# Graph-attention kernel: two PSUM banks for the projection prologue, an earlier output schedule, and reordered PE and DVE work at batch boundaries

A Trainium2 kernel in raw Bass, reviewed for correctness before it was run.

## The reference

~~~python
import numpy as np
import jax
import jax.numpy as jnp
def _softmax(x, axis=-1):
    return jax.nn.softmax(x, axis=axis)
def _gelu(x):
    return jax.nn.gelu(x, approximate=True)
def _silu(x):
    return jax.nn.silu(x)
def _sigmoid(x):
    return jax.nn.sigmoid(x)
def _layernorm(x, axis=-1, eps=1e-5):
    m = jnp.mean(x, axis=axis, keepdims=True)
    v = jnp.var(x, axis=axis, keepdims=True)
    return (x - m) / jnp.sqrt(v + eps)
def _scatter_add(tgt, idx, src, axis=0):
    return tgt.at[idx].add(src)
def _segment_sum(src, seg, n):
    return jax.ops.segment_sum(src, seg, n)
kernel_name = 'mk_adj_preln_d1_adj_256_011546'
def setup_inputs(seed: int = 0):
    np.random.seed(seed)
    _w = jnp.asarray
    def _rec_inputs():
        import jax
        import jax.numpy as jnp
        _gk = jax.random.key(seed)
        x = -0.0005207 + 1.001 * jax.random.normal(jax.random.fold_in(_gk, 1), (8, 2048, 256), jnp.float32)
        _a = jax.random.bernoulli(jax.random.fold_in(_gk, 2), 0.00195312, (8, 2048, 2048))
        adj = _a.astype(jnp.int32)
        return x, adj
    x, adj = _rec_inputs()
    def _L0_gnn_setup():
        import jax, jax.numpy as jnp
        import numpy as np
        ALPHA = 0.2
        MASK_FILL = -9000000000000000.0
        key = jax.random.key(seed)
        k1, k2, k3, k4 = jax.random.split(key, 4)
        bs, N, fin, fout = (4, 2048, 256, 256)
        h = jax.random.normal(k1, (bs, N, fin), dtype=jnp.float32)
        attn_mask = jax.random.randint(k2, (bs, N, N), 0, 2, dtype=jnp.int32)
        W = jax.random.normal(k3, (fin, fout), dtype=jnp.float32) * 0.0884
        a = jax.random.normal(k4, (2 * fout, 1), dtype=jnp.float32) * 0.105
        return {'h': h, 'attn_mask': attn_mask, 'W': W, 'a': a}
    _L0_gnn_all = _L0_gnn_setup()
    _L0_gnn_in = {k: v for k, v in _L0_gnn_all.items() if k in ('W', 'a', )}
    del _L0_gnn_all
    return {
        "x": x,
        "adj": adj,
        "L0_gnn_W": _L0_gnn_in["W"],
        "L0_gnn_a": _L0_gnn_in["a"],
    }
def reference(x, adj, L0_gnn_W, L0_gnn_a):
    import jax
    import jax.numpy as jnp
    def _L0_gnn_ref(h, attn_mask, W, a):
        import jax, jax.numpy as jnp
        import numpy as np
        ALPHA = 0.2
        MASK_FILL = -9000000000000000.0
        fout = W.shape[1]
        Wh = jnp.einsum('bnf,fo->bno', h, W)
        a1 = a[:fout, 0]
        a2 = a[fout:, 0]
        f1 = Wh @ a1
        f2 = Wh @ a2
        e = f1[:, :, None] + f2[:, None, :]
        e = jnp.where(e >= 0, e, ALPHA * e)
        attention = jnp.where(attn_mask > 0, e, MASK_FILL)
        attention = jax.nn.softmax(attention, axis=1)
        h_prime = jnp.einsum('bij,bjo->bio', attention, Wh)
        return jax.nn.elu(h_prime)
    h = jnp.maximum(_layernorm(x, axis=-1), 0.0)
    x = x + _L0_gnn_ref(h, adj, L0_gnn_W, L0_gnn_a)
    return x
_drawn_inputs = setup_inputs
def setup_inputs(seed=0):
    import zlib
    import numpy as np
    out = dict(_drawn_inputs(seed))
    spreads = {}
    factors = {}
    for name, (base, spread) in spreads.items():
        noise = np.random.default_rng([zlib.crc32(name.encode()), seed]).standard_normal(out[name].shape)
        drawn = base * np.exp(spread * noise) if base else spread * noise
        out[name] = jnp.asarray(drawn.astype(out[name].dtype))
    for name, factor in factors.items():
        out[name] = (out[name] * factor).astype(out[name].dtype)
    return out
~~~

## The kernel before

This version passed the check below.

~~~python
from contextlib import ExitStack
from math import log
import concourse.bass as bass
from concourse import mybir
ALU = mybir.AluOpType
ACT = mybir.ActivationFunctionType
AX_X = mybir.AxisListType.X
F32 = mybir.dt.float32
F16 = mybir.dt.float16
BF16 = mybir.dt.bfloat16
I32 = mybir.dt.int32
ABSMAX = bass.bass_isa.ReduceOp.absmax
P = 128
ALPHA = 0.2
EPS = 1e-5
NOT_AN_EDGE = 2.0 ** 56
P_BITS = 14
W_TOP = 16.0
def graph_attention(nc, x, adj, W, a, out):
    B, N, F = x.shape
    FO = W.shape[1]
    C = N // P
    HALF = N // 2
    NB = HALF // P
    G = C // 2
    KC = F // P
    FW = FO + 2
    R = 4
    RY = 8
    assert F == FO == 256 and C == 16 and NB == 8 and G == 8
    with ExitStack() as ctx:
        def sb(name, shape, dt):
            return ctx.enter_context(nc.sbuf_tensor(name, shape, dt))
        def psum(name, shape, dt):
            return ctx.enter_context(nc.psum_tensor(name, shape, dt))
        def sem(name):
            return ctx.enter_context(nc.semaphore(name))
        raw = sb("raw", [P, 2, C, P], I32)
        neg = sb("neg", [P, 2, C, P], BF16)
        f1_row = sb("f1_row", [P, N], F32)
        f1_row_leaky = sb("f1_row_leaky", [P, N], F32)
        prob = sb("prob", [P, 2, N], F32)
        direct = sb("direct", [P, 2, 2, HALF], F16)
        stored = sb("stored", [P, 2, G, 2, HALF], F16)
        wh = sb("wh", [P, C, FO], F32)
        v = sb("v", [P, C, 2, FO], F16)
        part = sb("part", [P, NB, FO], F32)
        z_direct = sb("z_direct", [P, NB, FO], F32)
        z_st = sb("z_st", [P, R, FO], F32)
        elu = sb("elu", [P, R, FO], F32)
        x_in = sb("x_in", [P, 2, F], F32)
        y = sb("y", [P, RY, FO], F32)
        xn = sb("xn", [P, 2, F], F32)
        h_t = sb("h_t", [P, 2, 2, KC, P], F16)
        f12 = sb("f12", [P, C, 2], F32)
        ident = sb("ident", [P, P], F32)
        ident_b = sb("ident_b", [P, P], BF16)
        w_flat, w_abs, a_flat, a_abs = (prob[:, 0, i * 512:(i + 1) * 512] for i in range(4))
        w_nat = w_flat.rearrange("p (k o) -> p k o", k=KC)
        a_row = a_flat.rearrange("p (s o) -> p s o", s=2)
        w_cat = prob[:, 1, 0:KC * FW].rearrange("p (k o) -> p k o", k=KC)
        w_hi = sb("w_hi", [P, KC, FW], F16)
        w_lo = sb("w_lo", [P, KC, FW], F16)
        tops = sb("tops", [P, 8], F32)
        stats = sb("stats", [P, 2, 6], F32)
        mv = sb("mv", [P, 2, 2], F32)
        var_eps = sb("var_eps", [P, 2], F32)
        rstd = sb("rstd", [P, 2], F32)
        offset = sb("offset", [P, 2], F32)
        minus_half = sb("minus_half", [P, 1], F32)
        top = sb("top", [P, 2, 2], F32)
        shift = sb("shift", [P, 2], F32)
        total = sb("total", [P, 2], F32)
        inv_total = sb("inv_total", [P, 2], F32)
        acc = psum("acc", [P, NB, FO], F32)
        acc_st = psum("acc_st", [P, 512], F32)
        tp = psum("tp", [P, 2, 512], F32)
        pre = psum("pre", [P, 512], F32)
        tp_b = [tp[:, h, :].bitcast(BF16) for h in range(2)]
        raw_in = [sem(f"raw_in{i}") for i in range(2)]
        x_in_s = [sem(f"x_in_s{i}") for i in range(2)]
        x_res_in = [sem(f"x_res_in{i}") for i in range(RY)]
        y_out = [sem(f"y_out{i}") for i in range(RY)]
        w_in = sem("w_in")
        ident_0 = sem("ident_0")
        ident_f = sem("ident_f")
        ident_ready = sem("ident_ready")
        const_ready = sem("const_ready")
        set_v = sem("set_v")
        w_max = sem("w_max")
        w_max_all = sem("w_max_all")
        w_ready = sem("w_ready")
        neg_ready = sem("neg_ready")
        tp_ready = sem("tp_ready")
        half_ready = sem("half_ready")
        row_scores = sem("row_scores")
        shift_ready = sem("shift_ready")
        prob_ready = sem("prob_ready")
        hi_direct = sem("hi_direct")
        hi_stored = sem("hi_stored")
        lo_direct = sem("lo_direct")
        lo_stored = sem("lo_stored")
        inv_ready = sem("inv_ready")
        v_hi = sem("v_hi")
        v_ready = sem("v_ready")
        direct_done = sem("direct_done")
        stored_done = sem("stored_done")
        part_ready = sem("part_ready")
        z_stored = sem("z_stored")
        z_direct_ready = sem("z_direct_ready")
        z_relu = sem("z_relu")
        z_exp = sem("z_exp")
        elu_ready = sem("elu_ready")
        y_ready = sem("y_ready")
        stats_s = sem("stats_s")
        mv_s = sem("mv_s")
        var_s = sem("var_s")
        rstd_s = sem("rstd_s")
        offset_s = sem("offset_s")
        xn_ready = sem("xn_ready")
        xt_ready = sem("xt_ready")
        ht_hi = sem("ht_hi")
        ht_ready = sem("ht_ready")
        wh_ps = sem("wh_ps")
        f_ready = sem("f_ready")
        wh_ready = sem("wh_ready")
        f1_piece = sem("f1_piece")
        f1_row_ready = sem("f1_row_ready")
        f1_leaky = sem("f1_leaky")
        passed_dve = sem("passed_dve")
        passed_sp = sem("passed_sp")
        k_out = tops[:, 5:6]
        k_f = tops[:, 6:7]
        LAST = B * C - 1
        def walk(eng, step):
            for j in range(-1, C):
                step(-1, j, -C + j)
            for j in range(C - 1):
                step(0, j, j)
            with eng.Fori(1, B - 1) as b:
                for j in range(-1, C - 1):
                    step(b, j, C + j)
            for j in range(-1, C):
                step(B - 1, j, LAST + 1 - C + j)
            for j in range(C):
                step(B, j, LAST + 1 + j)
        def chunk(s):
            return 0 <= s <= LAST
        def wait(eng, sem, count):
            if not isinstance(count, int) or count > 0:
                eng.wait_ge(sem, count)
        BEGUN = {**{q + 1: [q] for q in range(7)}, 8: [7, 8], 9: [9, 10], 10: [11], 11: [12], 12: [13], 13: [14, 15]}
        STORES = {j: BEGUN.get(j - 2, []) for j in range(-1, C)}
        STORES[C - 2] = BEGUN[C - 4] + BEGUN[C - 3]
        STORES[C - 1] = []
        def begun(j, s):
            return BEGUN.get(j, []) if s >= C else []
        def output_rows(b, i):
            r = (NB + i if i < NB else i - NB) * P
            return b - 1, slice(r, r + P)
        def h_prime(i):
            return z_st[:, i % R, :] if i < NB else z_direct[:, i - NB, :]
        block = ctx.enter_context(nc.Block())
        @block.sync
        def _(sp):
            sp.dma_start(w_nat, W.rearrange("(k p) o -> p k o", p=P)).then_inc(w_in, 16)
            sp.dma_start(a_flat,
                         a.rearrange("o one -> one o").to_broadcast([P, 2 * FO])).then_inc(w_in, 16)
            def step(b, j, s):
                t = C * b + j
                if chunk(s + 17):
                    wait(sp, xn_ready, t + 16)
                    c = j + 17
                    sp.dma_start(x_in[:, c % 2, :], x[b + c // C, c % C * P:(c % C + 1) * P, :]
                                 ).then_inc(x_in_s[c % 2], 16)
                if chunk(s + 2):
                    wait(sp, neg_ready, t + 1)
                    c = j + 2
                    sp.dma_start(raw[:, c % 2], adj[b + c // C].rearrange("(c p) j -> p c j", p=P)[
                        :, :, c % C * P:(c % C + 1) * P]).then_inc(raw_in[c % 2], 16)
                for i in begun(j, s):
                    sp.wait_ge(y_out[i % RY], 16 * (C // RY * (b - 1) + i // RY + 1))
                    sp.sem_inc(passed_sp, 1)
                    bo, rows = output_rows(b, i)
                    sp.dma_start(y[:, i % RY, :], x[bo, rows, :]).then_inc(x_res_in[i % RY], 16)
                for i in STORES[j] if s >= C else []:
                    sp.wait_ge(y_ready, C * (b - 1) + i + 1)
                    bo, rows = output_rows(b, i)
                    sp.dma_start(out[bo, rows, :], y[:, i % RY, :]).then_inc(y_out[i % RY], 16)
            for i in range(RY):
                sp.sem_inc(y_out[i], 16)
            walk(sp, step)
            for i in range(RY):
                sp.wait_ge(y_out[i], 16 * (C // RY * B + 1))
        @block.tensor
        def _(pe):
            def step(b, j, s):
                t = C * b + j
                def make_wh():
                    pe.wait_ge(ht_ready, t + 16)
                    if s == -15:
                        pe.wait_ge(w_ready, 1)
                    h = h_t[:, (j + 15) % 2]
                    terms = [(h_hilo, w, k) for h_hilo, w in ((0, w_hi), (0, w_lo), (1, w_hi)) for k in range(KC)]
                    for m, (part_h, w, k) in enumerate(terms):
                        last = nc.tensor.matmul(pre[:, 0:FW], h[:, part_h, k, :], w[:, k, :],
                                                start=(m == 0), stop=(m == len(terms) - 1))
                    last.then_inc(wh_ps, 1)
                def store_block():
                    ju = (j - 1) % C
                    q = ju % G
                    group = (ju // G + 1) % 2
                    pe.wait_ge(lo_stored, t - 1 - q)
                    if s - 1 > G:
                        if 1 <= ju <= G:
                            pe.wait_ge(z_stored, G * (b + (j - 1) // C - 1) + ju)
                        elif ju == 0:
                            pe.wait_ge(part_ready, G * (b + (j - 1) // C))
                        else:
                            pe.wait_ge(part_ready, G * (b + (j - 1) // C) + ju - G)
                    for c in range(G):
                        p_st = stored[:, group, c]
                        v_c = v[:, group * G + c]
                        rows = slice(q * P, (q + 1) * P)
                        nc.tensor.matmul(acc_st[:, 0:FO], p_st[:, 0, rows], v_c[:, 0, :], start=(c == 0), stop=False)
                        nc.tensor.matmul(acc_st[:, 0:FO], p_st[:, 0, rows], v_c[:, 1, :], start=False, stop=False)
                        last = nc.tensor.matmul(acc_st[:, 0:FO], p_st[:, 1, rows], v_c[:, 0, :], start=False,
                                                stop=(c == G - 1))
                    last.then_inc(stored_done, 1)
                def spread_f1(piece):
                    for m in range(4):
                        last = nc.tensor.matmul(tp[:, piece % 2, m * P:(m + 1) * P],
                                                f12[:, 4 * piece + m, 0:1].to_broadcast([P, P]), ident[:],
                                                start=True, stop=True)
                    last.then_inc(f1_piece, 1)
                if j == 0 and chunk(s):
                    pe.wait_ge(f_ready, t + 12)
                    wait(pe, half_ready, 2 * t)
                    if s == 0:
                        pe.wait_ge(ident_f, 1)
                    spread_f1(0)
                    spread_f1(1)
                if chunk(s + 15) and j == 0:
                    make_wh()
                if j == 0 and chunk(s):
                    pe.wait_ge(f1_row_ready, 4 * b + 1)
                    spread_f1(2)
                if G <= s - 1 <= LAST + G and j == 0:
                    store_block()
                if j == 0 and chunk(s):
                    pe.wait_ge(f_ready, t + 16)
                    pe.wait_ge(f1_row_ready, 4 * b + 2)
                    spread_f1(3)
                if chunk(s):
                    pe.wait_ge(neg_ready, t + 1)
                    if s == 0:
                        pe.wait_ge(ident_ready, 1)
                    for h in range(2):
                        wait(pe, half_ready, 2 * (t - 1) + h + 1)
                        if j == 0:
                            pe.wait_ge(f1_row_ready, 4 * b + 3 + h)
                        for m in range(NB):
                            last = nc.tensor.transpose(tp_b[h][:, m * P:(m + 1) * P], neg[:, j % 2, h * NB + m, :],
                                                       ident_b[:])
                        last.then_inc(tp_ready, 1)
                if G <= s - 1 <= LAST + G and j != 0:
                    store_block()
                if chunk(s + 15) and j != 0:
                    make_wh()
                if chunk(s - 1):
                    ju = (j - 1) % C
                    pe.wait_ge(lo_direct, t)
                    pe.wait_ge(v_ready, t)
                    if ju == 0:
                        wait(pe, z_direct_ready, b + (j - 1) // C)
                    p_d = direct[:, ju % 2]
                    for m in range(NB):
                        rows = slice(m * P, (m + 1) * P)
                        nc.tensor.matmul(acc[:, m, :], p_d[:, 0, rows], v[:, ju, 0, :],
                                         start=(ju == 0 and m % 2 == 0), stop=False, skip_group_check=True)
                        nc.tensor.matmul(acc[:, m, :], p_d[:, 0, rows], v[:, ju, 1, :],
                                         start=False, stop=False, skip_group_check=True)
                        last = nc.tensor.matmul(acc[:, m, :], p_d[:, 1, rows], v[:, ju, 0, :],
                                                start=False, stop=(ju == C - 1), skip_group_check=True)
                    last.then_inc(direct_done, 1)
                if chunk(s + 16):
                    pe.wait_ge(xn_ready, t + 17)
                    wait(pe, wh_ready, t + 16)
                    if s == -16:
                        pe.wait_ge(ident_f, 1)
                    for k in range(KC):
                        last = nc.tensor.transpose(pre[:, k * P:(k + 1) * P], xn[:, j % 2, k * P:(k + 1) * P], ident[:])
                    last.then_inc(xt_ready, 1)
            walk(pe, step)
        @block.scalar
        def _(act):
            def step(b, j, s):
                t = C * b + j
                if chunk(s + 15):
                    act.wait_ge(xt_ready, t + 16)
                    wait(act, wh_ps, t + 14)
                    nc.scalar.activation(h_t[:, (j + 15) % 2, 0].rearrange("p k c -> p (k c)"), pre[:, 0:F], ACT.Relu
                                         ).then_inc(ht_hi, 1)
                def copy_f1(piece):
                    act.wait_ge(f1_piece, 4 * b + piece + 1)
                    nc.scalar.copy(f1_row[:, piece * 512:(piece + 1) * 512], tp[:, piece % 2, :]
                                   ).then_inc(f1_row_ready, 1)
                if j == 0 and chunk(s):
                    copy_f1(0)
                    copy_f1(1)
                for i in begun(j - 1, s):
                    if i >= R:
                        act.wait_ge(y_ready, C * (b - 1) + i - R + 1)
                    if i < NB:
                        act.wait_ge(z_stored, G * (b - 1) + i + 1)
                    nc.scalar.activation(elu[:, i % R, :], h_prime(i), ACT.Relu, scale=-1.0).then_inc(z_relu, 1)
                for i in begun(j - 1, s):
                    act.wait_ge(z_relu, C * (b - 1) + i + 1)
                    nc.scalar.activation(elu[:, i % R, :], elu[:, i % R, :], ACT.Exp, scale=-1.0).then_inc(z_exp, 1)
                if chunk(s - 1):
                    ju = (j - 1) % C
                    act.wait_ge(inv_ready, t)
                    act.wait_ge(wh_ready, t)
                    if ju % G == 0:
                        wait(act, stored_done, t - 1 - G)
                    nc.scalar.activation(v[:, ju, 0, :], wh[:, ju, :], ACT.Copy, scale=inv_total[:, ju % 2:ju % 2 + 1]
                                         ).then_inc(v_hi, 1)
                if j == 0 and chunk(s):
                    copy_f1(2)
                if chunk(s + 16):
                    c = j % 2
                    act.wait_ge(offset_s, t + 17)
                    wait(act, xt_ready, t + 15)
                    nc.scalar.activation(xn[:, c, :], x_in[:, c, :], ACT.Identity, scale=rstd[:, c:c + 1],
                                         bias=offset[:, c:c + 1]).then_inc(xn_ready, 1)
                if j == 0 and chunk(s):
                    copy_f1(3)
                if chunk(s):
                    act.wait_ge(half_ready, 2 * t + 2)
                    act.wait_ge(shift_ready, t + 1)
                    wait(act, inv_ready, t - 1)
                    nc.scalar.activation(prob[:, j % 2, :], prob[:, j % 2, :], ACT.Exp, scale=-1.0,
                                         bias=shift[:, j % 2:j % 2 + 1],
                                         accum_out=total[:, j % 2:j % 2 + 1]).then_inc(prob_ready, 1)
                if chunk(s + 15):
                    act.wait_ge(wh_ps, t + 16)
                    act.wait_ge(f_ready, t + 16)
                    wait(act, v_ready, t)
                    nc.scalar.activation(wh[:, (j + 15) % C, :], pre[:, 0:FO], ACT.Copy, scale=2.0 ** P_BITS
                                         ).then_inc(wh_ready, 1)
                if chunk(s):
                    act.wait_ge(prob_ready, t + 1)
                    wait(act, direct_done, t - 1)
                    nc.scalar.copy(direct[:, j % 2, 0, :], prob[:, j % 2, 0:HALF]).then_inc(hi_direct, 1)
                    if j % G == 0:
                        wait(act, stored_done, t - G)
                    nc.scalar.copy(stored[:, j % C // G, j % G, 0, :], prob[:, j % 2, HALF:N]).then_inc(hi_stored, 1)
                if j == 1 and s >= C:
                    act.wait_ge(direct_done, C * b)
                    nc.scalar.activation(z_direct[:].rearrange("p m o -> p (m o)"), acc[:].rearrange("p m o -> p (m o)"),
                                         ACT.Copy, scale=k_out).then_inc(z_direct_ready, 1)
                if chunk(s - 1) and s - 1 >= G and (j - 1) % C >= G:
                    act.wait_ge(stored_done, t - G)
                    nc.scalar.activation(part[:, (j - 1) % G, :], acc_st[:, 0:FO], ACT.Copy, scale=k_out
                                         ).then_inc(part_ready, 1)
            walk(act, step)
        @block.vector
        def _(dve):
            links = [0]
            def link(ins):
                links[0] += 1
                ins.then_inc(set_v, 1)
                dve.wait_ge(set_v, links[0])
            dve.wait_ge(w_in, 32)
            nc.vector.scalar_tensor_tensor(out=w_abs, in0=w_flat, scalar=-1.0, in1=w_flat, op0=ALU.mult,
                                           op1=ALU.max)
            link(nc.vector.scalar_tensor_tensor(out=a_abs, in0=a_flat, scalar=-1.0, in1=a_flat, op0=ALU.mult,
                                                op1=ALU.max))
            nc.vector.reduce_max(tops[:, 0:1], w_abs, AX_X).then_inc(w_max, 1)
            link(nc.vector.reduce_max(tops[:, 1:2], a_abs, AX_X))
            dve.wait_ge(w_max_all, 1)
            link(nc.vector.tensor_scalar(tops[:, 2:3], tops[:, 1:2], 1e-30, None, ALU.max))
            link(nc.vector.tensor_scalar(tops[:, 3:4], tops[:, 7:8], 1e-30, None, ALU.max))
            link(nc.vector.reciprocal(tops[:, 0:2], tops[:, 2:4]))
            link(nc.vector.tensor_scalar(tops[:, 4:5], tops[:, 1:2], W_TOP, None, ALU.mult))
            link(nc.vector.tensor_scalar(tops[:, 5:6], tops[:, 3:4], 2.0 ** -P_BITS / W_TOP, None, ALU.mult))
            link(nc.vector.tensor_scalar(tops[:, 6:7], tops[:, 3:4], tops[:, 2:3], None, ALU.mult))
            link(nc.vector.tensor_scalar(tops[:, 6:7], tops[:, 6:7], -1.0 / W_TOP, None, ALU.mult))
            link(nc.vector.tensor_scalar(a_flat, a_flat, tops[:, 0:1], None, ALU.mult))
            link(nc.vector.tensor_scalar(w_cat[:, :, 0:FO], w_nat, tops[:, 4:5], None, ALU.mult))
            for k in range(KC):
                for side in range(2):
                    link(nc.vector.tensor_tensor(w_abs[:, 0:FO], w_cat[:, k, 0:FO], a_row[:, side, :], ALU.mult))
                    link(nc.vector.reduce_sum(w_cat[:, k, FO + side:FO + side + 1], w_abs[:, 0:FO], AX_X))
            link(nc.vector.tensor_scalar(w_cat[:, :, FO + 1:FW], w_cat[:, :, FO + 1:FW], 1.0 - ALPHA, None, ALU.mult))
            link(nc.vector.tensor_copy(w_hi[:], w_cat))
            nc.vector.tensor_tensor(w_lo[:], w_cat, w_hi[:], ALU.subtract).then_inc(w_ready, 1)
            def step(b, j, s):
                t = C * b + j
                def take_f():
                    dve.wait_ge(wh_ps, t + 16)
                    nc.vector.tensor_scalar(f12[:, (j + 15) % C, :], pre[:, FO:FW], k_f, None, ALU.mult
                                            ).then_inc(f_ready, 1)
                def split_h():
                    dve.wait_ge(ht_hi, t + 16)
                    nc.vector.scalar_tensor_tensor(out=h_t[:, (j + 15) % 2, 1].rearrange("p k c -> p (k c)"), in0=pre[:, 0:F],
                                                   scalar=0.0, in1=h_t[:, (j + 15) % 2, 0].rearrange("p k c -> p (k c)"),
                                                   op0=ALU.max, op1=ALU.subtract).then_inc(ht_ready, 1)
                def statistics():
                    c = (j + 17) % 2
                    dve.wait_ge(x_in_s[c], 16 * (C // 2 * b + (j + 17) // 2 + 1))
                    wait(dve, offset_s, t + 16)
                    nc.vector.bn_stats(stats[:, c, :], x_in[:, c, :]).then_inc(stats_s, 1)
                def aggregate():
                    c = (j + 17) % 2
                    dve.wait_ge(stats_s, t + 18)
                    dve.sem_inc(passed_dve, 1)
                    nc.vector.bn_aggr(mv[:, c, :], stats[:, c, :]).then_inc(mv_s, 1)
                def add_eps():
                    c = (j + 17) % 2
                    dve.wait_ge(mv_s, t + 18)
                    nc.vector.tensor_scalar(var_eps[:, c:c + 1], mv[:, c, 1:2], EPS, None, ALU.add).then_inc(var_s, 1)
                def make_mask():
                    j1 = j + 1
                    dve.wait_ge(raw_in[j1 % 2], 16 * (C // 2 * b + j1 // 2 + 1))
                    wait(dve, tp_ready, 2 * t)
                    nc.vector.tensor_scalar(neg[:, j1 % 2], raw[:, j1 % 2], 0.0, NOT_AN_EDGE, ALU.is_le, ALU.mult
                                            ).then_inc(neg_ready, 1)
                def split_v():
                    ju = (j - 1) % C
                    dve.wait_ge(v_hi, t)
                    nc.vector.scalar_tensor_tensor(out=v[:, ju, 1, :], in0=wh[:, ju, :],
                                                   scalar=inv_total[:, ju % 2:ju % 2 + 1],
                                                   in1=v[:, ju, 0, :], op0=ALU.mult, op1=ALU.subtract
                                                   ).then_inc(v_ready, 1)
                if chunk(s - 1):
                    dve.wait_ge(prob_ready, t)
                    ju = (j - 1) % 2
                    wait(dve, v_ready, t - 2)
                    nc.vector.reciprocal(inv_total[:, ju:ju + 1], total[:, ju:ju + 1]).then_inc(inv_ready, 1)
                if j == 0:
                    if chunk(s + 15):
                        split_h()
                    if chunk(s + 17):
                        statistics()
                    if chunk(s + 15):
                        take_f()
                    if chunk(s + 17):
                        aggregate()
                    if chunk(s - 1):
                        split_v()
                    if chunk(s + 17):
                        add_eps()
                    if chunk(s + 1):
                        make_mask()
                if chunk(s) and j == 0:
                    dve.wait_ge(f1_row_ready, 4 * (b + 1))
                    nc.vector.tensor_scalar(f1_row_leaky[:], f1_row[:], ALPHA, None, ALU.mult).then_inc(f1_leaky, 1)
                if chunk(s):
                    if j == 0:
                        dve.wait_ge(f1_leaky, b + 1)
                    wait(dve, lo_stored, t - 1)
                    nc.vector.scalar_tensor_tensor(out=prob[:, j % 2, :], in0=f1_row[:], scalar=f12[:, j % C, 1:2],
                                                   in1=f1_row_leaky[:], op0=ALU.add, op1=ALU.min
                                                   ).then_inc(row_scores, 1)
                if chunk(s + 15) and j != 0:
                    split_h()
                if chunk(s):
                    dve.wait_ge(row_scores, t + 1)
                    for h in range(2):
                        half = slice(h * HALF, (h + 1) * HALF)
                        dve.wait_ge(tp_ready, 2 * t + h + 1)
                        dve.sem_inc(passed_dve, 1)
                        nc.vector.tensor_tensor_reduce(
                            out=prob[:, j % 2, half], in0=tp_b[h], in1=prob[:, j % 2, half], scale=1.0, scalar=3.0e38,
                            op0=ALU.add, op1=ALU.min, accum_out=top[:, j % 2, h:h + 1]).then_inc(half_ready, 1)
                if chunk(s - 1) and j != 0:
                    split_v()
                if chunk(s):
                    dve.wait_ge(half_ready, 2 * t + 2)
                    nc.vector.tensor_scalar(shift[:, j % 2:j % 2 + 1], top[:, j % 2, 0:1], top[:, j % 2, 1:2],
                                            P_BITS * log(2.0), ALU.min, ALU.add).then_inc(shift_ready, 1)
                if chunk(s + 17) and j != 0:
                    statistics()
                for i in begun(j - 1, s):
                    dve.wait_ge(z_exp, C * (b - 1) + i + 1)
                    nc.vector.scalar_tensor_tensor(out=elu[:, i % R, :], in0=elu[:, i % R, :], scalar=-1.0,
                                                   in1=h_prime(i), op0=ALU.add, op1=ALU.max).then_inc(elu_ready, 1)
                if chunk(s + 15) and j != 0:
                    take_f()
                if chunk(s + 17) and j != 0:
                    aggregate()
                for i in begun(j, s):
                    if i < NB:
                        dve.wait_ge(stored_done, t - G)
                        dve.wait_ge(part_ready, G * (b - 1) + i + 1)
                        nc.vector.scalar_tensor_tensor(out=z_st[:, i % R, :], in0=acc_st[:, 0:FO], scalar=k_out,
                                                       in1=part[:, i, :], op0=ALU.mult, op1=ALU.add
                                                       ).then_inc(z_stored, 1)
                if chunk(s + 17) and j != 0:
                    add_eps()
                if chunk(s + 1) and j != 0:
                    make_mask()
                if chunk(s + 17):
                    c = (j + 17) % 2
                    dve.wait_ge(rstd_s, t + 18)
                    wait(dve, xn_ready, t + 16)
                    nc.vector.tensor_scalar(offset[:, c:c + 1], mv[:, c, 0:1], rstd[:, c:c + 1], -1.0, ALU.mult,
                                            ALU.mult).then_inc(offset_s, 1)
            walk(dve, step)
        @block.gpsimd
        def _(pool):
            nc.gpsimd.memset(ident[:], 0.0).then_inc(ident_0, 1)
            nc.gpsimd.memset(minus_half[:], -0.5).then_inc(const_ready, 1)
            pool.wait_ge(ident_0, 1)
            nc.gpsimd.affine_select(out=ident[:], in_=ident[:], compare_op=ALU.not_equal, fill=1.0, base=0,
                                    pattern=[[-1, P]], channel_multiplier=1).then_inc(ident_f, 1)
            pool.wait_ge(ident_f, 1)
            nc.gpsimd.tensor_copy(ident_b[:], ident[:]).then_inc(ident_ready, 1)
            pool.wait_ge(w_max, 1)
            nc.gpsimd.partition_all_reduce(tops[:, 7:8], tops[:, 0:1], P, ABSMAX).then_inc(w_max_all, 1)
            pool.wait_ge(const_ready, 1)
            def step(b, j, s):
                t = C * b + j
                c = j + 17
                if chunk(s + 17):
                    pool.wait_ge(var_s, t + 18)
                    wait(pool, xn_ready, t + 16)
                    nc.gpsimd.tensor_tensor(rstd[:, c % 2:c % 2 + 1], var_eps[:, c % 2:c % 2 + 1], minus_half[:],
                                            ALU.pow).then_inc(rstd_s, 1)
                if chunk(s):
                    pool.wait_ge(hi_direct, t + 1)
                    wait(pool, direct_done, t - 1)
                    nc.gpsimd.tensor_tensor(direct[:, j % 2, 1, :], prob[:, j % 2, 0:HALF], direct[:, j % 2, 0, :],
                                            ALU.subtract).then_inc(lo_direct, 1)
                    st = stored[:, j % C // G, j % G]
                    pool.wait_ge(hi_stored, t + 1)
                    nc.gpsimd.tensor_tensor(st[:, 1, :], prob[:, j % 2, HALF:N], st[:, 0, :], ALU.subtract
                                            ).then_inc(lo_stored, 1)
                for i in begun(j - 1, s):
                    pool.wait_ge(elu_ready, C * (b - 1) + i + 1)
                    pool.wait_ge(x_res_in[i % RY], 16 * (C // RY * (b - 1) + i // RY + 1))
                    nc.gpsimd.tensor_tensor(y[:, i % RY, :], y[:, i % RY, :], elu[:, i % R, :], ALU.add
                                            ).then_inc(y_ready, 1)
            walk(pool, step)
def kernel(x, adj, L0_gnn_W, L0_gnn_a):
    import numpy as np
    import concourse.bacc as bacc
    from concourse.bass_utils import run_bass_kernel_spmd
    nc = bacc.Bacc("TRN2", target_bir_lowering=False, num_devices=1)
    arrays, args = {}, []
    for name, value in (("x", x), ("adj", adj), ("W", L0_gnn_W), ("a", L0_gnn_a)):
        value = np.ascontiguousarray(value)
        arrays[f"in_{name}"] = value
        args.append(nc.dram_tensor(f"in_{name}", value.shape, mybir.dt.from_np(value.dtype), kind="ExternalInput").ap())
    y = nc.dram_tensor("out", args[0].shape, F32, kind="ExternalOutput").ap()
    graph_attention(nc, *args, y)
    result = run_bass_kernel_spmd(nc, [arrays], core_ids=[0])
    return result.results[0]["out"]
~~~

## The change

The change shortens the pipeline's serial stretches. Before the first attention chunk, the projection of successive chunks alternates between `pre` and the still idle `acc_st`, so PE can transpose chunk c+1 while chunk c is still being evacuated. The last output blocks are begun one step earlier, which lets the store schedule collapse to `begun(j - 2, s)`. At batch starts PE runs the stored-half block after the mask transposes, and DVE builds `f1_row_leaky` in two pieces. On other steps DVE writes the row scores before it inverts the softmax sums.

~~~diff
--- before.py
+++ after.py
@@ -145,15 +145,14 @@
             for j in range(C):
                 step(B, j, LAST + 1 + j)
         def chunk(s):
             return 0 <= s <= LAST
+        def work_bank(c, s):
+            return acc_st if s < 0 and c % 2 == 0 else pre
         def wait(eng, sem, count):
             if not isinstance(count, int) or count > 0:
                 eng.wait_ge(sem, count)
-        BEGUN = {**{q + 1: [q] for q in range(7)}, 8: [7, 8], 9: [9, 10], 10: [11], 11: [12], 12: [13], 13: [14, 15]}
-        STORES = {j: BEGUN.get(j - 2, []) for j in range(-1, C)}
-        STORES[C - 2] = BEGUN[C - 4] + BEGUN[C - 3]
-        STORES[C - 1] = []
+        BEGUN = {**{q + 1: [q] for q in range(7)}, 8: [7, 8], 9: [9, 10], 10: [11], 11: [12, 13], 12: [14, 15]}
         def begun(j, s):
             return BEGUN.get(j, []) if s >= C else []
         def output_rows(b, i):
             r = (NB + i if i < NB else i - NB) * P
@@ -182,9 +181,9 @@
                     sp.wait_ge(y_out[i % RY], 16 * (C // RY * (b - 1) + i // RY + 1))
                     sp.sem_inc(passed_sp, 1)
                     bo, rows = output_rows(b, i)
                     sp.dma_start(y[:, i % RY, :], x[bo, rows, :]).then_inc(x_res_in[i % RY], 16)
-                for i in STORES[j] if s >= C else []:
+                for i in begun(j - 2, s):
                     sp.wait_ge(y_ready, C * (b - 1) + i + 1)
                     bo, rows = output_rows(b, i)
                     sp.dma_start(out[bo, rows, :], y[:, i % RY, :]).then_inc(y_out[i % RY], 16)
             for i in range(RY):
@@ -202,9 +201,9 @@
                         pe.wait_ge(w_ready, 1)
                     h = h_t[:, (j + 15) % 2]
                     terms = [(h_hilo, w, k) for h_hilo, w in ((0, w_hi), (0, w_lo), (1, w_hi)) for k in range(KC)]
                     for m, (part_h, w, k) in enumerate(terms):
-                        last = nc.tensor.matmul(pre[:, 0:FW], h[:, part_h, k, :], w[:, k, :],
+                        last = nc.tensor.matmul(work_bank(j + 15, s)[:, 0:FW], h[:, part_h, k, :], w[:, k, :],
                                                 start=(m == 0), stop=(m == len(terms) - 1))
                     last.then_inc(wh_ps, 1)
                 def store_block():
                     ju = (j - 1) % C
@@ -232,8 +231,19 @@
                         last = nc.tensor.matmul(tp[:, piece % 2, m * P:(m + 1) * P],
                                                 f12[:, 4 * piece + m, 0:1].to_broadcast([P, P]), ident[:],
                                                 start=True, stop=True)
                     last.then_inc(f1_piece, 1)
+                def transpose_h():
+                    pe.wait_ge(xn_ready, t + 17)
+                    wait(pe, wh_ready, t + 16 if s >= 0 else t + 15)
+                    if s == -16:
+                        pe.wait_ge(ident_f, 1)
+                    for k in range(KC):
+                        last = nc.tensor.transpose(work_bank(j + 16, s)[:, k * P:(k + 1) * P],
+                                                   xn[:, j % 2, k * P:(k + 1) * P], ident[:])
+                    last.then_inc(xt_ready, 1)
+                if chunk(s + 16) and s < 0:
+                    transpose_h()
                 if j == 0 and chunk(s):
                     pe.wait_ge(f_ready, t + 12)
                     wait(pe, half_ready, 2 * t)
                     if s == 0:
@@ -244,10 +254,8 @@
                     make_wh()
                 if j == 0 and chunk(s):
                     pe.wait_ge(f1_row_ready, 4 * b + 1)
                     spread_f1(2)
-                if G <= s - 1 <= LAST + G and j == 0:
-                    store_block()
                 if j == 0 and chunk(s):
                     pe.wait_ge(f_ready, t + 16)
                     pe.wait_ge(f1_row_ready, 4 * b + 2)
                     spread_f1(3)
@@ -262,9 +270,9 @@
                         for m in range(NB):
                             last = nc.tensor.transpose(tp_b[h][:, m * P:(m + 1) * P], neg[:, j % 2, h * NB + m, :],
                                                        ident_b[:])
                         last.then_inc(tp_ready, 1)
-                if G <= s - 1 <= LAST + G and j != 0:
+                if G <= s - 1 <= LAST + G:
                     store_block()
                 if chunk(s + 15) and j != 0:
                     make_wh()
                 if chunk(s - 1):
@@ -282,25 +290,20 @@
                                          start=False, stop=False, skip_group_check=True)
                         last = nc.tensor.matmul(acc[:, m, :], p_d[:, 1, rows], v[:, ju, 0, :],
                                                 start=False, stop=(ju == C - 1), skip_group_check=True)
                     last.then_inc(direct_done, 1)
-                if chunk(s + 16):
-                    pe.wait_ge(xn_ready, t + 17)
-                    wait(pe, wh_ready, t + 16)
-                    if s == -16:
-                        pe.wait_ge(ident_f, 1)
-                    for k in range(KC):
-                        last = nc.tensor.transpose(pre[:, k * P:(k + 1) * P], xn[:, j % 2, k * P:(k + 1) * P], ident[:])
-                    last.then_inc(xt_ready, 1)
+                if chunk(s + 16) and s >= 0:
+                    transpose_h()
             walk(pe, step)
         @block.scalar
         def _(act):
             def step(b, j, s):
                 t = C * b + j
                 if chunk(s + 15):
                     act.wait_ge(xt_ready, t + 16)
                     wait(act, wh_ps, t + 14)
-                    nc.scalar.activation(h_t[:, (j + 15) % 2, 0].rearrange("p k c -> p (k c)"), pre[:, 0:F], ACT.Relu
+                    nc.scalar.activation(h_t[:, (j + 15) % 2, 0].rearrange("p k c -> p (k c)"),
+                                         work_bank(j + 15, s)[:, 0:F], ACT.Relu
                                          ).then_inc(ht_hi, 1)
                 def copy_f1(piece):
                     act.wait_ge(f1_piece, 4 * b + piece + 1)
                     nc.scalar.copy(f1_row[:, piece * 512:(piece + 1) * 512], tp[:, piece % 2, :]
@@ -345,9 +348,10 @@
                 if chunk(s + 15):
                     act.wait_ge(wh_ps, t + 16)
                     act.wait_ge(f_ready, t + 16)
                     wait(act, v_ready, t)
-                    nc.scalar.activation(wh[:, (j + 15) % C, :], pre[:, 0:FO], ACT.Copy, scale=2.0 ** P_BITS
+                    nc.scalar.activation(wh[:, (j + 15) % C, :], work_bank(j + 15, s)[:, 0:FO], ACT.Copy,
+                                         scale=2.0 ** P_BITS
                                          ).then_inc(wh_ready, 1)
                 if chunk(s):
                     act.wait_ge(prob_ready, t + 1)
                     wait(act, direct_done, t - 1)
@@ -398,13 +402,13 @@
             def step(b, j, s):
                 t = C * b + j
                 def take_f():
                     dve.wait_ge(wh_ps, t + 16)
-                    nc.vector.tensor_scalar(f12[:, (j + 15) % C, :], pre[:, FO:FW], k_f, None, ALU.mult
+                    nc.vector.tensor_scalar(f12[:, (j + 15) % C, :], work_bank(j + 15, s)[:, FO:FW], k_f, None, ALU.mult
                                             ).then_inc(f_ready, 1)
                 def split_h():
                     dve.wait_ge(ht_hi, t + 16)
-                    nc.vector.scalar_tensor_tensor(out=h_t[:, (j + 15) % 2, 1].rearrange("p k c -> p (k c)"), in0=pre[:, 0:F],
+                    nc.vector.scalar_tensor_tensor(out=h_t[:, (j + 15) % 2, 1].rearrange("p k c -> p (k c)"), in0=work_bank(j + 15, s)[:, 0:F],
                                                    scalar=0.0, in1=h_t[:, (j + 15) % 2, 0].rearrange("p k c -> p (k c)"),
                                                    op0=ALU.max, op1=ALU.subtract).then_inc(ht_ready, 1)
                 def statistics():
                     c = (j + 17) % 2
@@ -432,14 +436,16 @@
                     nc.vector.scalar_tensor_tensor(out=v[:, ju, 1, :], in0=wh[:, ju, :],
                                                    scalar=inv_total[:, ju % 2:ju % 2 + 1],
                                                    in1=v[:, ju, 0, :], op0=ALU.mult, op1=ALU.subtract
                                                    ).then_inc(v_ready, 1)
-                if chunk(s - 1):
+                def invert_sums():
+                    ju = (j - 1) % 2
                     dve.wait_ge(prob_ready, t)
-                    ju = (j - 1) % 2
                     wait(dve, v_ready, t - 2)
                     nc.vector.reciprocal(inv_total[:, ju:ju + 1], total[:, ju:ju + 1]).then_inc(inv_ready, 1)
                 if j == 0:
+                    if chunk(s - 1):
+                        invert_sums()
                     if chunk(s + 15):
                         split_h()
                     if chunk(s + 17):
                         statistics()
@@ -453,17 +459,21 @@
                         add_eps()
                     if chunk(s + 1):
                         make_mask()
                 if chunk(s) and j == 0:
-                    dve.wait_ge(f1_row_ready, 4 * (b + 1))
-                    nc.vector.tensor_scalar(f1_row_leaky[:], f1_row[:], ALPHA, None, ALU.mult).then_inc(f1_leaky, 1)
+                    for piece, cols in ((2, slice(0, 3 * 512)), (3, slice(3 * 512, N))):
+                        dve.wait_ge(f1_row_ready, 4 * b + piece + 1)
+                        nc.vector.tensor_scalar(f1_row_leaky[:, cols], f1_row[:, cols], ALPHA, None, ALU.mult
+                                                ).then_inc(f1_leaky, 1)
                 if chunk(s):
                     if j == 0:
-                        dve.wait_ge(f1_leaky, b + 1)
+                        dve.wait_ge(f1_leaky, 2 * (b + 1))
                     wait(dve, lo_stored, t - 1)
                     nc.vector.scalar_tensor_tensor(out=prob[:, j % 2, :], in0=f1_row[:], scalar=f12[:, j % C, 1:2],
                                                    in1=f1_row_leaky[:], op0=ALU.add, op1=ALU.min
                                                    ).then_inc(row_scores, 1)
+                if chunk(s - 1) and j != 0:
+                    invert_sums()
                 if chunk(s + 15) and j != 0:
                     split_h()
                 if chunk(s):
                     dve.wait_ge(row_scores, t + 1)
~~~

## The check

The check is the build for the chip, then a run in the instruction-level simulator with its race detector on. The run must end, and the outputs must be finite and agree with the reference within bounds. The ways it can end:

A. it passes
B. a data race: two accesses to the same memory (SBUF, PSUM or DRAM) that nothing orders, a PSUM bank conflict among them
C. a semaphore race: a wait that different increments can meet, or an increment or clear that is not ordered with a wait and can change what the wait sees
D. deadlock or hang: instructions wait on each other for ever, whether the build finds the cycle, the simulator stops, or the run times out
E. NaN or inf turns up in an output or on the way
F. wrong values: finite, but they differ from the reference by more than the check allows
G. a read of memory that was never written or still holds another tile's data, or an access out of bounds
H. the build refuses the kernel: no space, an operand or instruction that the hardware rules do not allow, or a check of the builder such as low-precision accumulation
I. the chip stops the program with an error

## The review, before the run

Outside the `Fori` loop, `t` equals the global step `s`; inside it `s` is fixed at C + j, which is `t` for b = 1. A semaphore count of n covers chunks 0 to n-1.

**Bank choice.** `transpose_h` uses `work_bank(j + 16, s)` for chunk s+16. One step later, `make_wh`, the Relu, `split_h`, `take_f` and the `wh` copy use `work_bank(j + 15, s)`, so the parity agrees.
- Chunk 14 is transposed at s=-2 and consumed at s=-1, both times in `acc_st`.
- The seam is chunk 15. It is written at s=-1 with c=31, so `pre`, and read at s=0, where every choice is `pre`.
- Chunk 16 is written at s=0 into `pre`.

**Reuse of a prologue bank (least trusted place).** The wait became `t + 16 if s >= 0 else t + 15`.
- At s=-14 chunk 2 enters `acc_st` after `wh_ready` 1, which is chunk 0. At s=-1 chunk 15 enters `pre` after `wh_ready` 14, which is chunk 13. Both are exactly the previous tenants.
- The `wh` copy waits on `f_ready`, so this wait also covers DVE's read.
- `make_wh` overwrites the transposes only after `ht_ready`, which follows ACT's and DVE's reads. No two engines meet in a bank.

**Handing `acc_st` to `store_block`.** The first block runs at s=9 without a drain wait. PE has already waited for `wh_ready` 16 at s=0, so chunk 14 has left. Its first matmul has `start=True`, which clears the bank's has_written bits (Trainium skill, "PSUM — Partial Sum Buffer").

**Prologue deadlock.** PE at step s needs `xn_ready` t+17 from ACT step s. ACT needs `xt_ready` t+16 from PE step s-1 and `offset_s` t+17 from DVE step s-1. DVE step s-1 needs only PE's `make_wh` of step s-1. Every edge goes back a step, so there is no cycle.

**`store_block` at j=0.** It now follows `spread_f1(3)` and the mask transposes.
- They need `f1_row_ready` up to 4b+4. ACT supplies this before its `stored` copy, the first ACT instruction of the step to wait for `stored_done` t-G.
- The block waits for `part_ready` G(b-1)+7, which earlier steps have produced.
- Overwriting `stored` group 0 and `v[0]` still waits for this block.

**`invert_sums` after the row scores.**
- The score write into `prob` is protected by `lo_stored` t-1. The pool reached that count after `hi_direct` and `hi_stored`, so losing the earlier `prob_ready` wait opens nothing.
- `inv_total` reuse keeps `v_ready` t-2, and `total` reuse keeps ACT's `inv_ready` t-1.
- The row scores do not need ACT's `v` of this step, so there is no cycle. At j=0, including the drain step s=LAST+1, the call sits in the first block.

**`f1_row_leaky` in pieces.** Columns 0:1536 wait for 4b+3 and 1536:2048 for 4b+4, while ACT writes only the last 512 columns. The two increments per batch match `2 * (b + 1)`. The previous batch's readers ended at the `row_scores` wait.

**Output schedule.** `BEGUN` still lists 0 to 15 once each, in order.
- The last store falls at j=14, inside the loop's -1 to 14 range.
- Blocks 12 and 13 load at j=11 into slots 4 and 5, stored at j=7 and 8. Blocks 14 and 15 load at j=12 into slots 6 and 7, stored at j=9 and 10.
- ACT step 12 needs `y_ready` for blocks 8 and 9, from pool steps 9 and 10. Step 13 needs blocks 10 and 11, from pool steps 10 and 11.
- Each `y_out` still gets two stores per batch, so the final `16 * (C // RY * B + 1)` is met.
- ACT does not wait on `y_ready` for i < R. The last `elu` reader is now earlier, at pool step 13, and later `lo_direct` and `direct_done` waits order it.

**Space, shapes and numerics.** PSUM stays at eight banks. The `[:, 0:258]` projection fits `acc_st`. Dtypes and arithmetic are unchanged, and the two-piece leaky row gives the same values.

What remains is some builder limit or an ordering edge the detector does not derive.

Chances: A 90%, B 4%, C 1%, D 2%, E 0.5%, F 1%, G 0.5%, H 1%, I 0%.

Forecast: A

## The result

The version passed the check.

## Which parts matter

Each of these was run through the same check:

- the change without its part at lines 248 to 293 (from `if G <= s - 1 <= LAST + G and j == 0:`) of the kernel before: failed with a data race ("PsumBankConflict: PSUM bank conflict (core 0): PE WRITE(pre) and the earlier Activation READ(pre) both use PSUM bank 7, partitions 0-31, and nothing orders them: the earlier instruction is Activation instruction #5 and engine PE is only synchronized with Activation instructions through #4. Two engines may not access one 2048-byte PSUM bank within the same 32-partition quadrant at the same time, reads included and whether or not their bytes overlap (here partitions 0-127 on Activation and 0-127 on PE): the bank is one single-ported RAM per partition and t")
- the change without its part at lines 442 to 466 (from `if chunk(s + 15):`) of the kernel before: deadlocked ("DeadlockException: Deadlock detected! / simulate(): machine quiescent with 42 timeline(s) still parked — deadlock: /   core 0 I-105: parked on SemWait { wait: SyncWait { sync_type: semaphore, id: 156, ant_name: Some("xn_ready"), wait_mode: sem_ge_imm, wait_value: Some(18), wait_reg: None }, receive_overhead_ns: 0 }")

## Why

The version passed, so the check found no fault in the orderings of the full change. The two runs with a part left out settle narrower points.

**One transpose per prologue chunk.** The first run kept the new `if chunk(s + 16) and s < 0:` call and also the old unconditional tail. Each prologue step then transposed twice and incremented `xt_ready` twice.
- At s=-16 the count reaches 2, which already meets the wait of ACT's Relu for chunk 1: `act.wait_ge(xt_ready, t + 16)` at s=-14. That Relu reads `pre`.
- ACT's instructions in order are xn 0, Relu 0, xn 1, `wh` 0, Relu 1. Relu 1 is the fifth, and the first that reads `pre`.
- PE's old tail at s=-15 waited for `wh_ready` 1, the fourth of these, and then wrote `pre`. This is the reported conflict: "only synchronized with Activation instructions through #4".

In the full change, `if chunk(s + 16) and s >= 0:` keeps the two calls disjoint, so each `xt_ready` value means one chunk. That run also restored the old place of `store_block`, but it failed in the prologue and says nothing about that move.

**Reuse of a prologue bank.** PE writes chunk s+16 over chunk s+14 of the same parity. The wait `t + 16 if s >= 0 else t + 15` needs `wh_ready` s+15, which counts chunk s+14's copy. ACT's `f_ready` wait before that copy covers DVE's read as well.
- A count of t+14 was not run. PE also waits there for `xn_ready` t+17, and ACT issues that `xn` after chunk s+14's `wh` copy, so at s<0 a shorter `wh_ready` count need not expose a reader.
- A count of t+16 at s<0 would hang (not run). In PE's step `transpose_h` stands before `make_wh`, and it would wait for a `wh` copy that itself waits for that later `make_wh`.

**The seam.** Chunk 15 enters `pre` at s=-1 (c=31) and is read at s=0, where `work_bank` always gives `pre`. Chunk 14 leaves `acc_st` by `wh_ready` 15. PE waits for 16 at s=0, and `store_block` first runs at s=9.

**`invert_sums`.** The second run left its definition in place but dropped both calls, so nothing incremented `inv_ready`.
- In ACT's step, `act.wait_ge(inv_ready, t)` stands before the `xn` activation. At s=1 ACT parks there, and chunk 17's increment of `xn_ready` to 18 never comes.
- In that step PE parks earlier on `v_ready` 1, DVE in `split_v` on `v_hi` 1, and the pool on `var_s` 19. By count, the printed wait for `xn_ready` 18 is therefore SP's first wait at s=2, behind ACT.

In the full change each chunk gets exactly one call, at j=0 in the first block or otherwise after the row scores. The scores do not depend on ACT's `v` of that step. `wait(dve, lo_stored, t - 1)` protects the `prob` slot, because the pool reaches that count only after `hi_direct` and `hi_stored`.

**`store_block` at j=0.** It now follows waits on `f1_row_ready`. ACT's four `copy_f1` calls stand before its first wait for `stored_done` t-G in that step, so there is no cycle.

**Leaky row and outputs.** Two `f1_leaky` increments per batch match `2 * (b + 1)`. `BEGUN` lists 0 to 15 once each, and the last stores fall at j=14.

The evidence does not test single waits, the `store_block` move, the two-piece leaky row or the new `BEGUN` on their own. The two failing runs are half-applied edits. They do not show that the older arrangement was wrong, since the kernel before passed whole.

## On a chip

No chip run is shown. The Trainium skill's "PSUM — Partial Sum Buffer" says that two engines in one bank and quadrant at once raise an error on the chip and can corrupt data. The alternation of `pre` and `acc_st` therefore rests on the same semaphores there, and any speed gain is unmeasured.

## The review in hindsight

The forecast was right. The deciding step was counting the previous tenant of each prologue bank: "At s=-14 chunk 2 enters `acc_st` after `wh_ready` 1, which is chunk 0." With the check that `f_ready` covers DVE's read, that closed the place named as least trusted. The first left-out run failed in that area, though through a doubled `xt_ready`, not a short `wh_ready` wait.

One argument was looser than its conclusion. "DVE step s-1 needs only PE's `make_wh` of step s-1" omits ACT's Relu of the same step, through `dve.wait_ge(ht_hi, t + 16)`. "Every edge goes back a step" is likewise not literal: Relu, `split_h`, `make_wh`, `take_f` and the `wh` copy form a chain inside one step. The chain is harmless, because ACT issues the Relu before `xn` and the `wh` copy, and the Relu's own waits are for PE's transposes of the step before and, through `wh_ps` t+14, a `make_wh` two steps back.

The review also did not state that the two `transpose_h` calls are disjoint in s, so that `xt_ready` rises once per chunk. The two conditions show it at once, and the first left-out run depends on it.

## What to carry to other kernels

When a step is given a second call site for part of the loop, check that the two conditions exclude each other. A doubled increment lets a consumer's wait pass a chunk early, and here it surfaced as a PSUM bank conflict. When inline code becomes a helper, check that it is called exactly once for each count its consumers wait for, because a semaphore that nothing increments can show up as a hang on a different semaphore in another engine. With two alternating banks, find the previous tenant of each and compare the wait's count with that tenant's last reader.
